# A change to a kernel

A Trainium2 kernel in raw Bass. Each change is traced through the code before it is run; then its result is given, and at the end why.

## The inputs

From the reference program:

~~~python
kernel_name = 'mk_conv_seq_d2_conv_nchw64_80d3bd'
~~~

The reference program's inputs, by name, type and shape:

~~~text
x: float32 [16, 64, 128, 128]
L0_conv_w1: float32 [64, 64, 20, 20]
L1_conv_w1: float32 [64, 64, 3, 3]
L1_conv_w2: float32 [64, 64, 3, 3]
L1_conv_bn0_g: float32 [64]
L1_conv_bn0_b: float32 [64]
L1_conv_bn0_m: float32 [64]
L1_conv_bn0_v: float32 [64]
L1_conv_bn1_g: float32 [64]
L1_conv_bn1_b: float32 [64]
L1_conv_bn1_m: float32 [64]
L1_conv_bn1_v: float32 [64]
L1_conv_bn2_g: float32 [64]
L1_conv_bn2_b: float32 [64]
L1_conv_bn2_m: float32 [64]
L1_conv_bn2_v: float32 [64]
L1_conv_prelu1_a: float32 [64]
L1_conv_prelu2_a: float32 [64]
~~~

## The kernel

This version passes the check below.

~~~python
from contextlib import ExitStack
import concourse.bass as bass
from concourse import mybir
ACT = mybir.ActivationFunctionType
ALU = mybir.AluOpType
F32 = mybir.dt.float32
F32R = mybir.dt.float32r
B, C, N, K = 16, 64, 128, 20
BP = B // 2
KE = K + 1
NF = 2 * K
NP = 2 * (K + 1)
NM = K * K
WLO, WHI = 33, 96
R = 4
EPS = 1e-5
CH = 16
XR = 4
CPP = 2 * C // CH
GI = 8
GPP = 2 * C // GI
MC = 25
NMC = NM // MC
WR = 8
MT = 100
WIDE, HALF = 128, 64
NE = 38
E0, E1, EPAD = 2, 36, 18
NEY = E1 - E0
NO = 36
G = 9
ZK = 3
JB = 7
HP = N + 2
MID0, MID1 = 36, 94
LA = 3
A_BANK, B_BANK, Z1_BANK, TURN_BANK = (0, 1, 2), 3, 4, 5
Y0_BANK, Z_BANK, Y_BANK = (7, 6, 7), (6, 7, 6, 6, 7, 6, 6, 6, 7), (7, 7, 6)
Z_PREV = (0, 0, 1, 3, 2, 4, 6, 7)
INVERSE_AT = {0: (0, 1), 1: (2,)}
CONV1_AT = {3: (0, 1), 4: (2,), 5: (3,), 6: (4, 5), 7: (6,), 8: (7, 8)}
TURN_Y_AT = {7: 0, 8: 1, 0: 2}
VS = 12
FILL = 8
def conv_seq_kernel(nc, x, wmix, wconv, pcol, prow, fwd, f2tab, bblur, cblur, ytab, lift, rowfun, ident, out):
    xs = x.rearrange("b (n i) h w -> (b n) h i w", i=CH)
    modes = nc.dram_tensor("modes", (B, NM, C), F32, kind="Internal").ap()
    with ExitStack() as ctx:
        def sem(name):
            return ctx.enter_context(nc.semaphore(name))
        def sb(name, shape, dt=F32, stack=ctx):
            return stack.enter_context(nc.sbuf_tensor(name, shape, dt))
        bank = ctx.enter_context(nc.psum_tensor("bank", [128, 8, 512], F32))
        ident_sb = sb("ident_sb", [128, 128])
        ytab_sb = sb("ytab_sb", [4 * K, WIDE])
        lift_sb = sb("lift_sb", [3 * NP, N])
        rowfun_sb = sb("rowfun_sb", [3 * NP, 3, N])
        pcol_sb = sb("pcol_sb", [128, 14])
        coef = sb("coef", [128, 18])
        w_hi = [sb(f"w_hi{l}", [128, (6, 8)[l], 128], F32R) for l in range(2)]
        w_lo = [sb(f"w_lo{l}", [128, (6, 8)[l], 128], F32R) for l in range(2)]
        yin = sb("yin", [4 * K, KE, 128])
        u = sb("u", [128, NE, NP])
        yr = sb("yr", [128, NE, NP])
        first = ExitStack()
        bblur_sb = sb("bblur_sb", [128, 3 * 10], stack=first)
        fwd_sb = sb("fwd_sb", [128, WIDE], stack=first)
        f2_sb = sb("f2_sb", [128, 2 * KE * KE + HALF], stack=first)
        cblur_sb = sb("cblur_sb", [C, WIDE], stack=first)
        prow_sb = sb("prow_sb", [128, 4, 128], stack=first)
        w_f = sb("w_f", [128, 2, 6, 128], stack=first)
        w_g = sb("w_g", [128, 8, 128], stack=first)
        var, inv, root = (sb(n, [128, 3 + 2 * 128], stack=first) for n in ("var", "inv", "root"))
        xbuf = sb("xbuf", [128, XR, CH, N], stack=first)
        tbuf = sb("tbuf", [128, 2 * C, NF], stack=first)
        hbuf = sb("hbuf", [128, BP + 2, KE * KE], stack=first)
        hblur = sb("hblur", [128, KE, KE], stack=first)
        xx = sb("xx", [128, NM * B + HALF - B], stack=first)
        wbuf = sb("wbuf", [128, WR, MC, C], stack=first)
        mixed = xbuf[0:C].rearrange("p r i w -> p (r i w)")[:, 0:B * NM].rearrange("p (b m) -> p b m", b=B)
        turned = tbuf[0:MT].rearrange("p i f -> p (i f)")[:, 0:4 * B * C].rearrange("p (g b c) -> p g b c", g=4, b=B)
        first.close()
        u_hi = sb("u_hi", [128, NE, NP], F32R)
        u_lo = sb("u_lo", [128, NE, NP], F32R)
        z = sb("z", [128, NO, 3 * NP])
        zt = sb("zt", [3 * NP, 512])
        yt = sb("yt", [3 * NP, NO // 3, 128])
        neg1 = sb("neg1", [128, 512])
        act_f = sb("act_f", [128, 4, HP])
        v_f = sb("v_f", [128, 4, 4, N // 2])
        v_hi = sb("v_hi", [128, VS + 2, 4, N // 2], F32R)
        v_lo = sb("v_lo", [128, VS + 2, 4, N // 2], F32R)
        m12 = sb("m12", [128, 4, 2, N // 2])
        pq = sb("pq", [128, 4, 2, N // 2])
        y2 = sb("y2", [128, 512])
        neg2 = sb("neg2", [128, 512])
        obuf = sb("obuf", [128, 2, C, N])
        consts_in = sem("consts_in")
        fwd_in = sem("fwd_in")
        x_in = [sem(f"x_in{s}") for s in range(XR)]
        rows_full = sem("rows_full")
        rows_out = sem("rows_out")
        modes_full = sem("modes_full")
        modes_out = sem("modes_out")
        hbuf_zeroed = sem("hbuf_zeroed")
        tap_done = sem("tap_done")
        hblur_ready = sem("hblur_ready")
        xx_ready = sem("xx_ready")
        w_in = [sem(f"w_in{s}") for s in range(WR)]
        mix_full = sem("mix_full")
        mix_out = sem("mix_out")
        turn_full = sem("turn_full")
        turn_out = sem("turn_out")
        modes_stored = sem("modes_stored")
        chain = sem("chain")
        zeroed = sem("zeroed")
        w_split = sem("w_split")
        inv_ready = sem("inv_ready")
        root_ready = sem("root_ready")
        coef_ready = sem("coef_ready")
        u_static = sem("u_static")
        yin_in = sem("yin_in")
        y_full = sem("y_full")
        u_out = sem("u_out")
        yr_out = sem("yr_out")
        u_hi_ready = sem("u_hi_ready")
        u_lo_ready = sem("u_lo_ready")
        z_full = sem("z_full")
        z_out = sem("z_out")
        zt_full = sem("zt_full")
        zt_out = sem("zt_out")
        yt_full = sem("yt_full")
        yt_out = sem("yt_out")
        z1_full = sem("z1_full")
        neg1_ready = sem("neg1_ready")
        act_ready = sem("act_ready")
        v_ready = sem("v_ready")
        v1_ready = sem("v1_ready")
        v_hi_ready = sem("v_hi_ready")
        v_lo_ready = sem("v_lo_ready")
        kept = sem("kept")
        wrapped = sem("wrapped")
        m12_full = sem("m12_full")
        m12_out = sem("m12_out")
        pq_ready = sem("pq_ready")
        conv_full = sem("conv_full")
        y2_ready = sem("y2_ready")
        act_zeroed = sem("act_zeroed")
        neg2_ready = sem("neg2_ready")
        cols_out = sem("cols_out")
        mid_ready = sem("mid_ready")
        stored = sem("stored")
        S0, SH0, B1, B2, C1, C2 = (coef[:, i:i + 1] for i in range(6))
        NC_CONST = 10
        block = ctx.enter_context(nc.Block())
        @block.sync
        def _(sp):
            def load_x(n, s):
                for half in range(2):
                    rows = slice(half * CH // 2, (half + 1) * CH // 2)
                    sp.dma_start(xbuf[:, s, rows], xs[n][:, rows]).then_inc(x_in[s], 16)
            sp.dma_start(fwd_sb[:, :], fwd).then_inc(fwd_in, 16)
            for s in range(XR):
                load_x(s, s)
            for dst, src in ((f2_sb[:, :], f2tab), (bblur_sb[:, :], bblur),
                             (cblur_sb[:, :], cblur), (ytab_sb[:, :], ytab), (lift_sb[:, :], lift),
                             (rowfun_sb[:, :, :], rowfun), (ident_sb[:, :], ident),
                             (pcol_sb[:, :], pcol), (prow_sb[:, :, :], prow), (w_f[:, :, :, :], wconv)):
                sp.dma_start(dst, src).then_inc(consts_in, 16)
            with sp.Fori(1, B * C // CH // XR) as r:
                for s in range(XR):
                    sp.wait_ge(rows_full, ((r - 1) * XR + s + 1) * (CH // GI))
                    load_x(r * XR + s, s)
            for g in range(4):
                sp.wait_ge(turn_out, 2 * g + 2)
                sp.dma_start(modes[:, g * MT:(g + 1) * MT, :].rearrange("b m c -> m b c"),
                             turned[:, g]).then_inc(modes_stored, 16)
            sp.wait_ge(modes_stored, 64)
            sp.wait_ge(zeroed, 1)
            def load_yin(b):
                src = modes[b].rearrange("(i j) c -> j i c", i=K)
                for q in range(4):
                    shift, par = q % 2, q // 2
                    sp.dma_start(yin[q * K:(q + 1) * K, shift:shift + K, par * C:(par + 1) * C],
                                 src).then_inc(yin_in, 16)
            def store(b, masked):
                sp.wait_ge(cols_out, G * b + 2 * G)
                sp.wait_ge(mid_ready, masked)
                sp.wait_ge(stored, 16 * b + 32)
                sp.dma_start(out[b].rearrange("c (t h) w -> t c (h w)", t=2),
                             obuf[:, b % 2].rearrange("p h w -> p (h w)")).then_inc(stored, 16)
            load_yin(0)
            sp.wait_ge(y_full, 3)
            load_yin(1)
            for b in range(2):
                sp.wait_ge(y_full, 3 * b + 6)
                load_yin(b + 2)
                store(b, FILL * (b + 1))
            with sp.Fori(2, B - 2) as b:
                sp.wait_ge(y_full, 3 * b + 6)
                load_yin(b + 2)
                store(b, 2 * FILL)
            store(B - 2, 2 * FILL)
            store(B - 1, 2 * FILL)
            sp.wait_ge(stored, 16 * (B + 2))
        @block.gpsimd
        def _(pool):
            pool.memset(yin[:, :, :], 0.0).then_inc(zeroed, 1)
            pool.wait_ge(modes_out, 4)
            for s in range(WR):
                pool.dma_start(wbuf[:, s], wmix[:, s * MC:(s + 1) * MC, :]).then_inc(w_in[s], 16)
            for s in range(WR):
                pool.wait_ge(mix_full, s + 1)
                pool.dma_start(wbuf[:, s], wmix[:, (s + WR) * MC:(s + WR + 1) * MC, :]).then_inc(w_in[s], 16)
            def transform(j):
                pool.wait_ge(act_ready, j + 1)
                pool.tensor_tensor(v_f[:, :, 0:4:3, :], act_f[:, :, 0:N].rearrange("p e (h s) -> p e s h", s=2),
                                   act_f[:, :, 2:2 + N].rearrange("p e (h s) -> p e s h", s=2), ALU.subtract)
                pool.tensor_tensor(v_f[:, :, 2, :], act_f[:, :, 2:2 + N:2], act_f[:, :, 1:1 + N:2],
                                   ALU.subtract).then_inc(v_ready, 1)
            def sums_and_differences(g):
                pool.wait_ge(m12_out, g + 2)
                pool.wait_ge(y2_ready, g + 3)
                pool.tensor_tensor(pq[:, :, 0], m12[:, :, 0], m12[:, :, 1], ALU.add)
                pool.tensor_tensor(pq[:, :, 1], m12[:, :, 0], m12[:, :, 1], ALU.subtract).then_inc(pq_ready, 1)
            def work(j):
                sums_and_differences(j - LA)
                transform(j)
            ahead = G + LA
            for j in range(LA):
                transform(j)
            with pool.Fori(LA, ahead) as j:
                work(j)
            for b in range(2):
                pool.wait_ge(cols_out, G * (b + 2))
                for f in range(FILL):
                    rows = slice(f * C // FILL, (f + 1) * C // FILL)
                    pool.tensor_copy(obuf[:, b, rows, MID0:MID1],
                                     obuf[:, b, rows, MID0 - 1:MID0].to_broadcast([128, C // FILL, MID1 - MID0])).then_inc(mid_ready, 1)
                    if b == 0:
                        work(ahead + f)
                if b == 0:
                    work(ahead + FILL)
            with pool.Fori(ahead + G, B * G) as j:
                work(j)
            for g in range(B * G - LA, B * G):
                sums_and_differences(g)
        @block.scalar
        def _(act):
            def rows_evac(i):
                for gi in range(GPP):
                    act.wait_ge(rows_full, GPP * i + gi + 1)
                    act.activation(tbuf[:, gi * GI:(gi + 1) * GI, :],
                                   bank[:, gi % 4, 0:GI * NF].rearrange("p (a b) -> p a b", a=GI),
                                   ACT.Copy).then_inc(rows_out, 1)
            act.wait_ge(inv_ready, 1)
            act.activation(root[:, :], inv[:, :], ACT.Sqrt).then_inc(root_ready, 1)
            with act.Fori(0, BP) as i:
                rows_evac(i)
            with act.Fori(0, NMC // WR) as q:
                for s in range(WR):
                    act.wait_ge(mix_full, q * WR + s + 1)
                    act.activation(mixed[:, :, bass.ds((q * WR + s) * MC, MC)].rearrange("p b m -> p m b"),
                                   bank[0:C, 6 + s % 2, 0:MC * B].rearrange("p (m b) -> p m b", m=MC),
                                   ACT.Copy).then_inc(mix_out, 1)
            act.wait_ge(coef_ready, 1)
            act.wait_ge(u_static, 1)
            def u_evac(b, ts):
                for t in ts:
                    act.wait_ge(y_full, 3 * b + t + 1)
                    src = bank[:, Y0_BANK[t], 0:JB * 2 * NEY].rearrange("p (j s e) -> p j s e", j=JB, s=2)
                    dst = u[:, E0:E1, :].rearrange("p e (s j) -> p j s e", s=2)[:, t * JB:(t + 1) * JB]
                    if t > 0:
                        for s in range(2):
                            last = act.activation(dst[:, :, s], src[:, :, s], ACT.Copy, scale=S0)
                    else:
                        for s in range(2):
                            act.activation(dst[:, 1:, s], src[:, 1:, s], ACT.Copy, scale=S0)
                        act.activation(dst[:, 0, 1], src[:, 0, 1], ACT.Copy, scale=S0)
                        for e0, e1 in ((0, EPAD - E0), (EPAD + 1 - E0, NEY)):
                            last = act.activation(dst[:, 0, 0, e0:e1], src[:, 0, 0, e0:e1], ACT.Identity,
                                                  scale=S0, bias=SH0)
                    last.then_inc(u_out, 1)
                if 2 in ts:
                    act.wait_ge(u_out, 3 * b + 3)
                    act.activation(u_hi[:, :, :], u[:, :, :], ACT.Copy).then_inc(u_hi_ready, 1)
            def z_evac(b, ns):
                for n in ns:
                    k, kh = n // 3, n % 3
                    act.wait_ge(z_full, 9 * b + n + 1)
                    src = bank[:, Z_BANK[n], 0:12 * NP].rearrange("p (e q) -> p e q", e=12)
                    dst = z[:, 12 * k:12 * k + 12, kh * NP:(kh + 1) * NP]
                    if kh == 1:
                        act.activation(dst[:, :, 0:1], src[:, :, 0:1], ACT.Identity, bias=B1)
                        last = act.activation(dst[:, :, 1:], src[:, :, 1:], ACT.Copy)
                    else:
                        last = act.activation(dst, src, ACT.Copy)
                    last.then_inc(z_out, 1)
            def zt_evac(b, j):
                act.wait_ge(zt_full, G * b + j + 1)
                if j % G == 4:
                    act.activation(zt[:, 0:192], bank[0:3 * NP, TURN_BANK, 0:192], ACT.Copy)
                    act.activation(zt[:, 192:320], bank[0:3 * NP, TURN_BANK, 192:320], ACT.Copy, scale=0.0)
                    last = act.activation(zt[:, 320:512], bank[0:3 * NP, TURN_BANK, 320:512], ACT.Copy)
                else:
                    last = act.activation(zt[:, :], bank[0:3 * NP, TURN_BANK, :], ACT.Copy)
                last.then_inc(zt_out, 1)
            def neg_lift(b, j):
                act.wait_ge(z1_full, G * b + j + 1)
                act.activation(neg1[:, :], bank[:, Z1_BANK, :], ACT.Relu, scale=-1.0).then_inc(neg1_ready, 1)
            def hi(b, j):
                act.wait_ge(v_ready, G * b + j + 1)
                act.wait_ge(v1_ready, G * b + j + 1)
                at = 4 * (j % 3)
                last = act.activation(v_hi[:, at:at + 4], v_f[:, :, :, :], ACT.Copy)
                if j % 3 == 0:
                    last = act.activation(v_hi[:, VS], v_f[:, 0], ACT.Copy)
                last.then_inc(v_hi_ready, 1)
            def step(b, g, more):
                if 0 <= g + LA - 1 < more:
                    hi(b, g + LA - 1)
                if g >= 0:
                    act.wait_ge(m12_full, G * b + g + 1)
                    act.activation(m12[:, :, :, :], bank[:, B_BANK, :].rearrange("p (e s h) -> p e s h", e=4, s=2),
                                   ACT.Copy).then_inc(m12_out, 1)
                if g + LA < more:
                    neg_lift(b, g + LA)
                if g + LA + 1 < more:
                    zt_evac(b, g + LA + 1)
                if g >= 0:
                    act.wait_ge(y2_ready, G * b + g + 4)
                    act.activation(neg2[:, :], y2[:, :], ACT.Relu, scale=-1.0).then_inc(neg2_ready, 1)
            u_evac(0, range(3))
            z_evac(0, range(9))
            zt_evac(0, 0)
            for g in range(-LA, 0):
                step(0, g, 2 * G)
            with act.Fori(0, B - 1) as b:
                for g in range(G):
                    step(b, g, 2 * G)
                    u_evac(b + 1, INVERSE_AT.get(g, ()))
                    z_evac(b + 1, CONV1_AT.get(g, ()))
            for g in range(G):
                step(B - 1, g, G)
        @block.vector
        def _(dve):
            steps = [0]
            def link(ins):
                steps[0] += 1
                ins.then_inc(chain, 1)
                dve.wait_ge(chain, steps[0])
            dve.memset(coef[:, 16:17], 0.0).then_inc(m12_out, 1)
            dve.memset(coef[:, 17:18], 0.0).then_inc(y2_ready, 3)
            dve.memset(coef[:, 6:7], 0.0).then_inc(modes_out, 1)
            dve.memset(coef[:, 8:9], 0.0).then_inc(cols_out, G)
            dve.memset(coef[:, 9:10], 0.0).then_inc(stored, 32)
            dve.wait_ge(consts_in, 16 * NC_CONST)
            for l in range(3):
                link(dve.tensor_scalar(var[:, l:l + 1], pcol_sb[:, 4 * l + 3:4 * l + 4], EPS, None, ALU.add))
            for l in range(2):
                link(dve.tensor_scalar(var[:, 3 + l * 128:3 + (l + 1) * 128], prow_sb[:, 2 * l + 1], EPS, None, ALU.add))
            dve.reciprocal(inv[:, :], var[:, :]).then_inc(inv_ready, 1)
            dve.wait_ge(root_ready, 1)
            link(dve.tensor_tensor(inv[:, :], root[:, :], root[:, :], ALU.mult))
            link(dve.tensor_tensor(inv[:, :], inv[:, :], var[:, :], ALU.mult))
            link(dve.tensor_scalar(inv[:, :], inv[:, :], -0.5, 1.5, ALU.mult, ALU.add))
            link(dve.tensor_tensor(root[:, :], root[:, :], inv[:, :], ALU.mult))
            for l in range(3):
                g, be, m = (pcol_sb[:, 4 * l + i:4 * l + i + 1] for i in range(3))
                s = S0 if l == 0 else coef[:, 9 + l:10 + l]
                sh = (SH0, B1, B2)[l]
                link(dve.tensor_tensor(s, root[:, l:l + 1], g, ALU.mult))
                link(dve.tensor_tensor(coef[:, 13:14], m, s, ALU.mult))
                link(dve.tensor_tensor(sh, be, coef[:, 13:14], ALU.subtract))
            for l in range(2):
                link(dve.tensor_scalar((C1, C2)[l], pcol_sb[:, 12 + l:13 + l], -1.0, 1.0, ALU.mult, ALU.add))
            link(dve.memset(u[:, :, :], 0.0))
            link(dve.memset(yr[:, :, :], 0.0))
            for e0, e1 in ((0, E0), (E1, NE)):
                link(dve.tensor_scalar(u[:, e0:e1, 0], u[:, e0:e1, 0], SH0, None, ALU.add))
                link(dve.tensor_scalar(yr[:, e0:e1, 0], yr[:, e0:e1, 0], B2, None, ALU.add))
            dve.memset(coef[:, 14:15], 0.0).then_inc(coef_ready, 1)
            dve.memset(coef[:, 15:16], 0.0).then_inc(u_static, 1)
            for l in range(2):
                link(dve.tensor_tensor(prow_sb[:, 2 * l], prow_sb[:, 2 * l], root[:, 3 + l * 128:3 + (l + 1) * 128], ALU.mult))
                for t in range(6):
                    link(dve.tensor_tensor(w_f[:, l, t], w_f[:, l, t], prow_sb[:, 2 * l], ALU.mult))
                src = w_f[:, 0]
                if l == 1:
                    src, g = w_g[:, :, :], [w_f[:, 1, 2 * k:2 * k + 2] for k in range(3)]
                    link(dve.tensor_tensor(w_g[:, 6:8], g[0], g[2], ALU.add))
                    link(dve.tensor_tensor(w_g[:, 2:4], w_g[:, 6:8], g[1], ALU.add))
                    link(dve.tensor_tensor(w_g[:, 4:6], w_g[:, 6:8], g[1], ALU.subtract))
                    link(dve.tensor_scalar(w_g[:, 2:6], w_g[:, 2:6], 0.5, None, ALU.mult))
                    link(dve.tensor_copy(w_g[:, 0:2], g[0]))
                    link(dve.tensor_scalar(w_g[:, 6:8], g[2], -1.0, None, ALU.mult))
                link(dve.tensor_copy(w_hi[l][:, :, :], src))
                dve.tensor_tensor(w_lo[l][:, :, :], src, w_hi[l][:, :, :].bitcast(F32),
                                  ALU.subtract).then_inc(w_split, 1)
            def taps(first, last):
                ds = [d for d in range(-2, 3) if (d >= 0 or not first) and (d <= 0 or not last)]
                return [(d, None) for d in ds] + [(d, s) for d in ds for s in range(2) if (d, s) not in ((-2, 0), (2, 1))]
            def spread(i, edge, done):
                dve.wait_ge(modes_full, i + 1)
                todo = taps(edge == 0, edge == 2)
                for n, (d, s) in enumerate(todo):
                    if s is None:
                        rows, from_rows, col = slice(0, 128), slice(0, 128), d + 2
                    else:
                        rows, from_rows, col = slice(s * C, (s + 1) * C), slice((1 - s) * C, (2 - s) * C), d + 7
                        dve.wait_ge(tap_done, done + todo.index((d, None)) + 1)
                    acc = hbuf[rows, i + d + 1, :]
                    last = dve.scalar_tensor_tensor(acc, bank[from_rows, 4, 0:KE * KE],
                                                    bblur_sb[rows, edge * 10 + col:edge * 10 + col + 1],
                                                    acc, ALU.mult, ALU.add)
                    last.then_inc(tap_done, 1)
                dve.wait_ge(tap_done, done + len(todo))
                dve.memset(coef[:, 7:8], 0.0).then_inc(modes_out, 1)
            def sums(t):
                dve.tensor_copy(hblur[:, :, :], hbuf[:, t + 1, :].rearrange("p (i j) -> p i j", i=KE)).then_inc(hblur_ready, 1)
                dve.wait_ge(hblur_ready, t + 1)
                v = xx[:, 0:NM * B].rearrange("p (i j b) -> p i j b", i=K, b=B)
                for s in range(2):
                    h = hblur[s * C:(s + 1) * C]
                    a, n = h[:, 0:K, 0:K], h[:, K:0:-1, K:0:-1]
                    dve.tensor_tensor(v[0:C, :, :, t * 2 + s], a, n, ALU.add)
                    last = dve.tensor_tensor(v[C:2 * C, :, :, t * 2 + s], a, n, ALU.subtract)
                last.then_inc(xx_ready, 1)
                dve.wait_ge(xx_ready, t + 1)
            dve.memset(xx[:, NM * B:], 0.0)
            dve.memset(hbuf[:, :, :], 0.0).then_inc(hbuf_zeroed, 1)
            dve.wait_ge(hbuf_zeroed, 1)
            n_first, n_mid = len(taps(True, False)), len(taps(False, False))
            spread(0, 0, 0)
            spread(1, 1, n_first)
            with dve.Fori(2, BP - 1) as i:
                spread(i, 1, i * n_mid + (n_first - n_mid))
                sums(i - 2)
            spread(BP - 1, 2, n_first + (BP - 2) * n_mid)
            for t in range(BP - 3, BP):
                sums(t)
            for n in range(8):
                g, half = n // 2, n % 2
                dve.wait_ge(turn_full, n + 1)
                dve.tensor_copy(turned[:, g, half * 8:half * 8 + 8, :],
                                bank[0:MT, n % 4, :].rearrange("p (b c) -> p b c", b=8)).then_inc(turn_out, 1)
            dve.wait_ge(modes_stored, 64)
            dve.memset(act_f[:, :, 0:1], 0.0)
            dve.memset(act_f[:, :, HP - 1:HP], 0.0).then_inc(act_zeroed, 1)
            def yr_evac(b, ts):
                for t in ts:
                    dve.wait_ge(u_out, 3 * b + t + 1)
                    src = bank[:, Y0_BANK[t], 0:JB * 2 * NEY].rearrange("p (j s e) -> p j s e", j=JB, s=2)
                    dst = yr[:, E0:E1, :].rearrange("p e (s j) -> p j s e", s=2)[:, t * JB:(t + 1) * JB]
                    if t > 0:
                        last = dve.tensor_copy(dst, src)
                    else:
                        dve.tensor_copy(dst[:, 1:], src[:, 1:])
                        dve.tensor_copy(dst[:, 0, 1], src[:, 0, 1])
                        last = dve.tensor_scalar(dst[:, 0, 0], src[:, 0, 0], B2, None, ALU.add)
                    last.then_inc(yr_out, 1)
            def u_split(b):
                dve.wait_ge(u_hi_ready, b + 1)
                dve.tensor_tensor(u_lo[:, :, :], u[:, :, :], u_hi[:, :, :].bitcast(F32),
                                  ALU.subtract).then_inc(u_lo_ready, 1)
            def prelu1(b, j):
                dve.wait_ge(neg1_ready, G * b + j + 1)
                if j > 0 or not isinstance(b, int):
                    dve.wait_ge(v_ready, G * b + j)
                    dve.wait_ge(v1_ready, G * b + j)
                dve.scalar_tensor_tensor(act_f[:, :, 1:1 + N], neg1[:, :].rearrange("p (e h) -> p e h", e=4), C1,
                                         bank[:, Z1_BANK, :].rearrange("p (e h) -> p e h", e=4),
                                         ALU.mult, ALU.add).then_inc(act_ready, 1)
                dve.wait_ge(act_ready, G * b + j + 1)
                dve.tensor_tensor(v_f[:, :, 1, :], act_f[:, :, 1:1 + N:2], act_f[:, :, 2:2 + N:2],
                                  ALU.add).then_inc(v1_ready, 1)
            def lo(b, j):
                dve.wait_ge(v_hi_ready, G * b + j + 1)
                at = 4 * (j % 3)
                last = dve.tensor_tensor(v_lo[:, at:at + 4], v_f[:, :, :, :], v_hi[:, at:at + 4].bitcast(F32), ALU.subtract)
                if j % 3 == 0:
                    last = dve.tensor_tensor(v_lo[:, VS], v_f[:, 0], v_hi[:, VS].bitcast(F32), ALU.subtract)
                last.then_inc(v_lo_ready, 1)
            def yt_evac(b, t):
                dve.wait_ge(yt_full, 3 * b + t + 1)
                dve.tensor_copy(yt[:, 4 * t:4 * t + 4, :], bank[0:3 * NP, Y_BANK[t], :].rearrange(
                    "p (q c) -> p q c", q=4)).then_inc(yt_out, 1)
            def sum2(b, g):
                dve.wait_ge(pq_ready, G * b + g + 1)
                dve.wait_ge(conv_full, G * b + g + 1)
                dve.wait_ge(cols_out, G * b + g + G)
                dve.tensor_tensor(y2[:, :].rearrange("p (e h s) -> p e s h", e=4, s=2), pq[:, :, :, :],
                                  bank[:, A_BANK[g % 3], :].rearrange("p (e s h) -> p e s h", e=4, s=2),
                                  ALU.add).then_inc(y2_ready, 1)
            def columns(b, g):
                dve.wait_ge(neg2_ready, G * b + g + 1)
                if g == 0:
                    dve.wait_ge(stored, 16 * (b + 1))
                e = 4 * g + 1
                runs = [(e, 4)] if g != 4 else [(e, 1), (e + 2, 2)]
                for e0, ne in runs:
                    w0 = 2 * e0 + 92 if e0 < EPAD else 2 * (e0 - EPAD - 1)
                    q = (e0 - e) * N
                    for par in range(2):
                        rows = slice(par * C, (par + 1) * C)
                        for half in range(2):
                            cols = slice(half * 64, half * 64 + 64)
                            sneg, spos = (v[rows, q:q + ne * N].rearrange("p (e h) -> p e h", e=ne)[:, :, cols]
                                          for v in (neg2, y2))
                            dst = obuf[half * C:(half + 1) * C, b % 2, :, w0 + par:w0 + par + 2 * ne - 1:2]
                            last = dve.scalar_tensor_tensor(dst.rearrange("p h e -> p e h"), sneg,
                                                            C2[rows, :], spos, ALU.mult, ALU.add)
                last.then_inc(cols_out, 1)
            def step(b, g, more):
                if g > 0:
                    columns(b, g - 1)
                if 0 <= g + LA - 1 < more:
                    lo(b, g + LA - 1)
                if g in (0, G):
                    yt_evac(b + g // G, TURN_Y_AT[0])
                elif g in TURN_Y_AT and more > G:
                    yt_evac(b + 1, TURN_Y_AT[g])
                if g + LA < more:
                    prelu1(b, g + LA)
                if g >= 0:
                    sum2(b, g)
            dve.wait_ge(act_zeroed, 1)
            yr_evac(0, range(3))
            u_split(0)
            yt_evac(0, 0)
            yt_evac(0, 1)
            for g in range(-LA, 0):
                step(0, g, 2 * G)
            dve.wait_ge(v_lo_ready, 1)
            dve.tensor_copy(v_lo[:, VS + 1], v_lo[:, 0])
            dve.tensor_copy(v_hi[:, VS + 1], v_hi[:, 0]).then_inc(kept, 1)
            step(0, 0, 2 * G)
            with dve.Fori(0, B - 1) as b:
                yr_evac(b + 1, INVERSE_AT[0])
                for g in range(1, G + 1):
                    step(b, g, 2 * G)
                    if g == 1:
                        yr_evac(b + 1, INVERSE_AT[1])
                    elif g == 2:
                        u_split(b + 1)
            for g in range(1, G):
                if g == G - 2:
                    dve.wait_ge(kept, 1)
                    dve.tensor_copy(v_lo[:, VS], v_lo[:, VS + 1])
                    dve.tensor_copy(v_hi[:, VS], v_hi[:, VS + 1]).then_inc(wrapped, 1)
                step(B - 1, g, G)
            columns(B - 1, G - 1)
        @block.tensor
        def _(pe):
            pe.wait_ge(fwd_in, 16)
            def forward(i):
                for c in range(CPP):
                    s = c % XR
                    pe.wait_ge(x_in[s], 32 * (i * (CPP // XR) + c // XR + 1))
                    for half in range(CH // GI):
                        gi = c * (CH // GI) + half
                        if gi >= 4:
                            pe.wait_ge(rows_out, GPP * i + gi - 3)
                        for q in range(GI):
                            last = pe.matmul(bank[:, gi % 4, q * NF:q * NF + WIDE], xbuf[:, s, half * GI + q, :],
                                             fwd_sb[:, :], start=True, stop=True)
                        last.then_inc(rows_full, 1)
                pe.wait_ge(consts_in, 16 * NC_CONST)
                pe.wait_ge(rows_out, GPP * (i + 1))
                pe.wait_ge(modes_out, i + 1)
                for s in range(2):
                    for e in range(KE):
                        for f in range(2):
                            at = (f * KE + e) * KE
                            last = pe.matmul(bank[s * C:(s + 1) * C, 4, e * KE:e * KE + HALF],
                                             tbuf[:, s * C:(s + 1) * C, f * K + e % K],
                                             f2_sb[:, at:at + HALF], start=f == 0, stop=f == 1)
                last.then_inc(modes_full, 1)
            with pe.Fori(0, BP) as i:
                forward(i)
            pe.wait_ge(xx_ready, BP)
            with pe.Fori(0, NMC // WR) as q:
                for s in range(WR):
                    pe.wait_ge(w_in[s], 16 * (q + 1))
                    if s >= 2:
                        pe.wait_ge(mix_out, q * WR + s - 1)
                    for m in range(MC):
                        last = pe.matmul(bank[0:C, 6 + s % 2, m * B:m * B + HALF], wbuf[:, s, m, :],
                                         xx[:, bass.ds(((q * WR + s) * MC + m) * B, HALF)], start=True, stop=True)
                    last.then_inc(mix_full, 1)
                pe.wait_ge(mix_out, q * WR + WR)
            for n in range(8):
                g, half = n // 2, n % 2
                if n >= 4:
                    pe.wait_ge(turn_out, n - 3)
                for q in range(8):
                    wide = WIDE if q < 7 else C
                    last = pe.matmul(bank[0:MT, n % 4, q * C:q * C + wide],
                                     mixed[:, half * 8 + q, g * MT:(g + 1) * MT], cblur_sb[:, 0:wide],
                                     start=True, stop=True)
                last.then_inc(turn_full, 1)
            def inverse_w(b, ts):
                for t in ts:
                    if t == 0:
                        pe.wait_ge(yin_in, 64 * (b + 1))
                        if not isinstance(b, int):
                            pe.wait_ge(z_out, 9 * b)
                    elif t == 1:
                        if not isinstance(b, int):
                            pe.wait_ge(yt_out, 3 * b)
                    else:
                        pe.wait_ge(yr_out, 3 * b + 1)
                    for q in range(JB):
                        wide = WIDE if q < JB - 1 else 2 * NEY
                        last = pe.matmul(bank[:, Y0_BANK[t], q * 2 * NEY:q * 2 * NEY + wide],
                                         yin[:, t * JB + q, :], ytab_sb[:, 0:wide], start=True, stop=True)
                    last.then_inc(y_full, 1)
            def conv1(b, ns):
                for n in ns:
                    k, kh = n // 3, n % 3
                    if n == 0:
                        pe.wait_ge(yr_out, 3 * b + 3)
                        pe.wait_ge(u_hi_ready, b + 1)
                        pe.wait_ge(u_lo_ready, b + 1)
                    if n == 8:
                        pe.wait_ge(yt_out, 3 * b + 2)
                    elif n >= 2:
                        pe.wait_ge(z_out, 9 * b + Z_PREV[n])
                    terms = [(w, v, t) for t in range(2) for w, v in ((w_hi[0], u_hi), (w_hi[0], u_lo), (w_lo[0], u_hi))]
                    for m, (w, v, t) in enumerate(terms):
                        last = pe.matmul(bank[:, Z_BANK[n], 0:12 * NP], w[:, 2 * kh + t, :],
                                         v[:, 12 * k + t:12 * k + t + 12, :], start=m == 0, stop=m == len(terms) - 1)
                    last.then_inc(z_full, 1)
            def turn_z(b, j):
                pe.wait_ge(z_out, 9 * b + 3 * (j // 3) + 3)
                if j > 0 or not isinstance(b, int):
                    pe.wait_ge(zt_out, G * b + j)
                for q in range(4):
                    last = pe.transpose(bank[0:3 * NP, TURN_BANK, q * 128:(q + 1) * 128],
                                        z[:, 4 * (j % G) + q, :], ident_sb[:, :])
                last.then_inc(zt_full, 1)
            def turn_y(b, t):
                if t == 1:
                    pe.wait_ge(yt_out, 3 * b + 1)
                else:
                    pe.wait_ge(z_out, 9 * b + (5 if t == 0 else 8))
                for q in range(4):
                    e = E0 - 1 + 3 * (4 * t + q)
                    last = pe.transpose(bank[0:3 * NP, Y_BANK[t], q * 128:(q + 1) * 128],
                                        yr[:, e:e + 3, :], ident_sb[:, :])
                last.then_inc(yt_full, 1)
            def lift_rows(b, j):
                pe.wait_ge(zt_out, G * b + j + 1)
                if j > 0 or not isinstance(b, int):
                    pe.wait_ge(act_ready, G * b + j)
                for q in range(4):
                    last = pe.matmul(bank[:, Z1_BANK, q * N:(q + 1) * N], zt[:, q * 128:(q + 1) * 128],
                                     lift_sb[:, :], start=True, stop=True)
                last.then_inc(z1_full, 1)
            def conv2(b, g, more, part):
                halves = {m: bank[:, bk, :].rearrange("p (e s h) -> p e s h", e=4, s=2)[:, :, s]
                          for m, bk, s in ((0, A_BANK[g % 3], 0), (3, A_BANK[g % 3], 1), (1, B_BANK, 0), (2, B_BANK, 1))}
                def products(ms, t):
                    at = 4 * (g % 3) + t
                    for m in ms:
                        for k, (w, v) in enumerate(((w_hi[1], v_hi), (w_hi[1], v_lo), (w_lo[1], v_hi))):
                            last = pe.matmul(halves[m], w[:, 2 * m + t, :], v[:, at:at + 4, m, :],
                                             start=t == 0 and k == 0 and m == ms[0],
                                             stop=t == 1 and k == 2 and m == 2)
                    return last
                if part == 1:
                    pe.wait_ge(y2_ready, G * b + g + 1)
                    for t in range(2):
                        products((0, 3), t)
                    if g % 3 == 0:
                        pe.wait_ge(yt_out, 3 * b + g // 3 + 1)
                    for q in range(4):
                        n = 4 * g + q
                        last = pe.matmul(bank[:, A_BANK[g % 3], q * N:(q + 1) * N], yt[:, n // 3, :],
                                         rowfun_sb[:, n % 3, :], start=False, stop=q == 3)
                    last.then_inc(conv_full, 1)
                    return
                pe.wait_ge(v_lo_ready, G * b + g + 1)
                pe.wait_ge(m12_out, G * b + g + 1)
                products((1, 2), 0)
                if g + 1 < more:
                    pe.wait_ge(v_lo_ready, G * b + g + 2)
                else:
                    pe.wait_ge(wrapped, 1)
                products((1, 2), 1).then_inc(m12_full, 1)
            def step(b, g, more):
                if g >= 0:
                    conv2(b, g, more, 0)
                if g == 0:
                    turn_y(b, TURN_Y_AT[0])
                elif g in TURN_Y_AT and more > G:
                    turn_y(b + 1, TURN_Y_AT[g])
                if g + LA < more:
                    lift_rows(b, g + LA)
                if g + LA + 1 < more:
                    turn_z(b, g + LA + 1)
                if g >= 0:
                    conv2(b, g, more, 1)
            pe.wait_ge(w_split, 2)
            inverse_w(0, range(3))
            conv1(0, range(6))
            turn_y(0, 0)
            conv1(0, (6,))
            turn_y(0, 1)
            conv1(0, (7, 8))
            turn_z(0, 0)
            for g in range(-LA, 0):
                step(0, g, 2 * G)
            with pe.Fori(0, B - 1) as b:
                for g in range(G):
                    step(b, g, 2 * G)
                    inverse_w(b + 1, INVERSE_AT.get(g, ()))
                    conv1(b + 1, CONV1_AT.get(g, ()))
            for g in range(G):
                step(B - 1, g, G)
def tables():
    import numpy as np
    r = np.arange(-R, R + 1, dtype=np.float32)
    kern = np.exp(-0.5 * (r / 1.0) ** 2)
    kern = (kern / kern.sum()).astype(np.float32).astype(np.float64)
    def blur_matrix(n):
        m = np.zeros((n, n))
        for i in range(n):
            for d in range(2 * R + 1):
                m[i, min(max(i + d - R, 0), n - 1)] += kern[d]
        return m
    pos = np.arange(N)
    ang = 2 * np.pi / N
    k = np.arange(K)
    ke = np.arange(KE) % K
    fwd = np.concatenate([np.cos(ang * pos[:, None] * k), np.sin(ang * pos[:, None] * k)], 1)
    cw, sw = np.cos(ang * pos[:, None] * ke), np.sin(ang * pos[:, None] * ke)
    cw1, sw1 = np.cos(ang * (pos[:, None] + 1) * ke), np.sin(ang * (pos[:, None] + 1) * ke)
    ca, sa = np.cos(ang * ke)[None, :, None], np.sin(ang * ke)[None, :, None]
    f2 = np.stack([cw[:, None] - sa * cw1[:, None] - ca * sw1[:, None],
                   -sw[:, None] - ca * cw1[:, None] + sa * sw1[:, None]], 1)
    bb, mb = np.zeros((2, C, 3, 10)), blur_matrix(B)
    for edge, i in enumerate((0, 3, BP - 1)):
        for d in range(-2, 3):
            if 0 <= i + d < BP:
                for s in range(2):
                    bb[s, :, edge, d + 2] = mb[2 * (i + d) + s, 2 * i + s]
                    bb[s, :, edge, d + 7] = mb[2 * (i + d) + s, 2 * i + 1 - s]
    bb = bb.reshape(128, 30)
    cb = blur_matrix(C).T
    blur = blur_matrix(N)
    j = np.arange(KE)
    rc, rs = blur @ np.cos(ang * pos[:, None] * j), blur @ np.sin(ang * pos[:, None] * j)
    funs = np.concatenate([rc, rs], 1).T
    lift = np.zeros((3, NP, N))
    lift[0, :, 1:] = funs[:, :-1]
    lift[1] = funs
    lift[2, :, :-1] = funs[:, 1:]
    rowfun = np.zeros((3, NP, 3, N))
    for q in range(3):
        rowfun[q, :, q] = np.concatenate([funs[:, 0::2], funs[:, 1::2]], 1)
    rowfun = rowfun.reshape(3 * NP, 3, N)
    keep = ((pos < WLO) | (pos >= WHI)).astype(np.float64)
    scale = 0.5 / (N * N)
    rc, rs = rc * keep[:, None] * scale, rs * keep[:, None] * scale
    yt = np.zeros((4 * K, 2, NEY))
    for e in range(E0, E1):
        if e == EPAD:
            continue
        for par in range(2):
            w = (2 * e + 92 if e < EPAD else 2 * (e - EPAD - 1)) + par
            at = 2 * K * par
            yt[at:at + K, 0, e - E0] = rc[w, :K]
            yt[at + K:at + 2 * K, 0, e - E0] = -rs[w, 1:]
            yt[at:at + K, 1, e - E0] = -rs[w, :K]
            yt[at + K:at + 2 * K, 1, e - E0] = -rc[w, 1:]
    fwd = np.pad(fwd, ((0, 0), (0, WIDE - NF)))
    f2 = np.pad(f2.reshape(N, 2 * KE * KE), ((0, 0), (0, HALF)))
    cb = np.pad(cb, ((0, 0), (0, WIDE - C)))
    out = dict(fwd=fwd, f2tab=f2, bblur=bb, cblur=cb, ytab=np.pad(yt.reshape(4 * K, 2 * NEY), ((0, 0), (0, WIDE - 2 * NEY))),
               lift=lift.reshape(3 * NP, N), rowfun=rowfun, ident=np.eye(128))
    return {n: np.ascontiguousarray(a.astype(np.float32)) for n, a in out.items()}
def kernel(**inputs):
    import numpy as _np
    import concourse.bacc as _bacc
    from concourse import mybir as _mybir
    from concourse.bass_utils import run_bass_kernel_spmd as _run
    a = {n: _np.asarray(v) for n, v in inputs.items()}
    w0 = a["L0_conv_w1"]
    neg = (-_np.arange(K)) % K
    w0n = w0[:, :, neg][:, :, :, neg]
    wmix = _np.concatenate([w.transpose(0, 2, 3, 1).reshape(C, NM, C) for w in (w0, w0n)], 0)
    wconv = _np.zeros((2, 3, 2, 2, C, 2, C), _np.float32)
    for l, name in enumerate(("L1_conv_w1", "L1_conv_w2")):
        wt = a[name].transpose(2, 3, 1, 0)
        for t in range(2):
            for pi in range(2):
                for po in range(2):
                    kw = 2 * t + pi - po
                    if 0 <= kw <= 2:
                        wconv[l, :, t, pi, :, po, :] = wt[:, kw]
    wconv = wconv.transpose(3, 4, 0, 1, 2, 5, 6).reshape(128, 2, 6, 128)
    cols = [a[f"L1_conv_bn{l}_{p}"] for l in range(3) for p in "gbmv"] + [a["L1_conv_prelu1_a"], a["L1_conv_prelu2_a"]]
    pcol = _np.tile(_np.stack(cols, 1), (2, 1))
    rows = _np.stack([a["L1_conv_bn1_g"], a["L1_conv_bn1_v"], a["L1_conv_bn2_g"], a["L1_conv_bn2_v"]])
    prow = _np.tile(_np.tile(rows, (1, 2))[None], (128, 1, 1))
    host = dict(x=a["x"], wmix=wmix, wconv=wconv, pcol=pcol, prow=prow, **tables())
    nc = _bacc.Bacc("TRN2", target_bir_lowering=False, num_devices=1)
    arrays, args = {}, {}
    for name, v in host.items():
        v = _np.ascontiguousarray(v)
        arrays[f"in_{name}_dram"] = v
        args[name] = nc.dram_tensor(f"in_{name}_dram", v.shape, _mybir.dt.from_np(v.dtype), kind="ExternalInput").ap()
    args["out"] = nc.dram_tensor("out_0_dram", (B, C, N, N), F32, kind="ExternalOutput").ap()
    conv_seq_kernel(nc, **args)
    r = _run(nc, [arrays], core_ids=[0])
    return r.results[0]["out_0_dram"]
~~~

## The check

Each version is built for the chip and then run in the instruction-level simulator with its race detector on. The run must end, and the outputs must be finite and agree with the reference within bounds. A version can fail by a data race, a semaphore race, a deadlock, NaN or inf, wrong values, a read of memory that it has not written, or a refusal by the build. The simulator fills memory that was never written with NaN and refuses most reads of bytes that still belong to an earlier tile. The race detector takes semaphore waits and drains, with what follows from them, as order. Queue order serves between TensorE's matmuls and transposes, except in the row-tile case below; on another engine it does not order a compute instruction's write after an earlier compute instruction's read, whatever the distance. It also counts as data races, when nothing orders them, two engines on one PSUM bank and 32-partition quadrant, reads included; two matmuls from different row tiles of one tiling mode into one bank and quadrant; and two Pool instructions in which different Q7 cores both read or both write the same 16 partitions, the cores being counted from each operand's start partition. A wait on an engine's compute instruction covers its earlier compute instructions. Most reads of SBUF or PSUM bytes last written under another tensor's name are refused, padding included.

## Change 1, to the kernel above

~~~diff
--- before.py
+++ after.py
@@ -162,20 +162,23 @@
             sp.dma_start(fwd_sb[:, :], fwd).then_inc(fwd_in, 16)
             for s in range(XR):
                 load_x(s, s)
+            def reload_x(r):
+                for s in range(XR):
+                    sp.wait_ge(rows_full, ((r - 1) * XR + s + 1) * (CH // GI))
+                    load_x(r * XR + s, s)
+            reload_x(1)
             for dst, src in ((f2_sb[:, :], f2tab), (bblur_sb[:, :], bblur),
                              (cblur_sb[:, :], cblur), (ytab_sb[:, :], ytab), (lift_sb[:, :], lift),
                              (rowfun_sb[:, :, :], rowfun), (ident_sb[:, :], ident),
                              (pcol_sb[:, :], pcol), (prow_sb[:, :, :], prow), (w_f[:, :, :, :], wconv)):
                 sp.dma_start(dst, src).then_inc(consts_in, 16)
-            with sp.Fori(1, B * C // CH // XR) as r:
-                for s in range(XR):
-                    sp.wait_ge(rows_full, ((r - 1) * XR + s + 1) * (CH // GI))
-                    load_x(r * XR + s, s)
-            for g in range(4):
-                sp.wait_ge(turn_out, 2 * g + 2)
-                sp.dma_start(modes[:, g * MT:(g + 1) * MT, :].rearrange("b m c -> m b c"),
-                             turned[:, g]).then_inc(modes_stored, 16)
-            sp.wait_ge(modes_stored, 64)
+            with sp.Fori(2, B * C // CH // XR) as r:
+                reload_x(r)
+            for n in range(8):
+                half, g = n // 4, n % 4
+                sp.wait_ge(turn_out, n + 1)
+                sp.dma_start(modes[half * 8:half * 8 + 8, g * MT:(g + 1) * MT, :].rearrange("b m c -> m b c"),
+                             turned[:, g, half * 8:half * 8 + 8]).then_inc(modes_stored, 16)
             sp.wait_ge(zeroed, 1)
             def load_yin(b):
                 src = modes[b].rearrange("(i j) c -> j i c", i=K)
@@ -189,7 +192,9 @@
                 sp.wait_ge(stored, 16 * b + 32)
                 sp.dma_start(out[b].rearrange("c (t h) w -> t c (h w)", t=2),
                              obuf[:, b % 2].rearrange("p h w -> p (h w)")).then_inc(stored, 16)
+            sp.wait_ge(modes_stored, 64)
             load_yin(0)
+            sp.wait_ge(modes_stored, 128)
             sp.wait_ge(y_full, 3)
             load_yin(1)
             for b in range(2):
@@ -206,8 +211,9 @@
         @block.gpsimd
         def _(pool):
             pool.memset(yin[:, :, :], 0.0).then_inc(zeroed, 1)
-            pool.wait_ge(modes_out, 4)
             for s in range(WR):
+                if s % 2 == 0:
+                    pool.wait_ge(modes_out, 2 + s // 2)
                 pool.dma_start(wbuf[:, s], wmix[:, s * MC:(s + 1) * MC, :]).then_inc(w_in[s], 16)
             for s in range(WR):
                 pool.wait_ge(mix_full, s + 1)
@@ -253,9 +259,10 @@
                     act.activation(tbuf[:, gi * GI:(gi + 1) * GI, :],
                                    bank[:, gi % 4, 0:GI * NF].rearrange("p (a b) -> p a b", a=GI),
                                    ACT.Copy).then_inc(rows_out, 1)
+            rows_evac(0)
             act.wait_ge(inv_ready, 1)
             act.activation(root[:, :], inv[:, :], ACT.Sqrt).then_inc(root_ready, 1)
-            with act.Fori(0, BP) as i:
+            with act.Fori(1, BP) as i:
                 rows_evac(i)
             with act.Fori(0, NMC // WR) as q:
                 for s in range(WR):
@@ -330,7 +337,9 @@
                 if g >= 0:
                     act.wait_ge(y2_ready, G * b + g + 4)
                     act.activation(neg2[:, :], y2[:, :], ACT.Relu, scale=-1.0).then_inc(neg2_ready, 1)
-            u_evac(0, range(3))
+            u_evac(0, (0, 1))
+            act.wait_ge(modes_stored, 128)
+            u_evac(0, (2,))
             z_evac(0, range(9))
             zt_evac(0, 0)
             for g in range(-LA, 0):
@@ -440,13 +449,10 @@
             for t in range(BP - 3, BP):
                 sums(t)
             for n in range(8):
-                g, half = n // 2, n % 2
+                g, half = n % 4, n // 4
                 dve.wait_ge(turn_full, n + 1)
                 dve.tensor_copy(turned[:, g, half * 8:half * 8 + 8, :],
                                 bank[0:MT, n % 4, :].rearrange("p (b c) -> p b c", b=8)).then_inc(turn_out, 1)
-            dve.wait_ge(modes_stored, 64)
-            dve.memset(act_f[:, :, 0:1], 0.0)
-            dve.memset(act_f[:, :, HP - 1:HP], 0.0).then_inc(act_zeroed, 1)
             def yr_evac(b, ts):
                 for t in ts:
                     dve.wait_ge(u_out, 3 * b + t + 1)
@@ -524,8 +530,11 @@
                     prelu1(b, g + LA)
                 if g >= 0:
                     sum2(b, g)
+            yr_evac(0, range(3))
+            dve.wait_ge(modes_stored, 128)
+            dve.memset(act_f[:, :, 0:1], 0.0)
+            dve.memset(act_f[:, :, HP - 1:HP], 0.0).then_inc(act_zeroed, 1)
             dve.wait_ge(act_zeroed, 1)
-            yr_evac(0, range(3))
             u_split(0)
             yt_evac(0, 0)
             yt_evac(0, 1)
@@ -590,7 +599,7 @@
                     last.then_inc(mix_full, 1)
                 pe.wait_ge(mix_out, q * WR + WR)
             for n in range(8):
-                g, half = n // 2, n % 2
+                g, half = n % 4, n // 4
                 if n >= 4:
                     pe.wait_ge(turn_out, n - 3)
                 for q in range(8):
~~~

### Trace

1. The hunks, in order.
 - SP: `reload_x` is defined, and `reload_x(1)` is hoisted above the constant loads; the `Fori` now starts at 2. This touches `xbuf`, `x_in`, `rows_full` and `consts_in`.
 - SP: four `modes` stores become eight, half-batch major. This touches `turned`, `modes`, `turn_out` and `modes_stored` (total now 128).
 - SP: `wait_ge(modes_stored, 64)` stands before `load_yin(0)`, and 128 before `load_yin(1)`.
 - Pool: the single `modes_out >= 4` becomes 2, 3, 4, 5 over the eight `wbuf` slots.
 - ACT: `rows_evac(0)` moves before `inv_ready`; the `Fori` starts at 1.
 - ACT: `u_evac(0, ...)` is split around a wait for 128.
 - DVE and PE: the turn order becomes `g, half = n % 4, n // 4`. DVE also does `yr_evac(0)` before its wait for 128 and the `act_f` memsets.

2. Hoisted reload: can SP block for ever before it issues the constants? `reload_x(1)` waits for `rows_full` at 2, 4, 6 and 8.
 - PE in `forward(0)` reaches gi = 7 needing `rows_out >= gi - 3`, that is 4.
 - ACT now runs `rows_evac(0)` first, with no wait on `inv_ready`, so it supplies those counts.
 - PE's `consts_in` wait comes after all sixteen gi. Chunks 4 to 7 need the reloads, which are issued before the constants. SP then issues the ten constant loads and `consts_in` reaches 160.
 - DVE computes `inv`, ACT gets `inv_ready` and returns `root`. No cycle forms here.

3. Reload counts: B*C//CH//XR = 1024/16/4 = 16, so r = 1 plus 2..15 covers chunks 4 to 63. A slot's second load is issued after `rows_full` shows that its chunk was consumed, and PE counted `x_in[s] >= 32` before that. Hence `x_in[s]` rounds are ordered. This closes.

4. ACT ordering: `rows_evac(1)` overwrites `tbuf`, which PE's modes matmuls for i = 0 read. It waits for `rows_full >= 17`, which PE raises only after those matmuls, and a wait on an engine's compute instruction covers its earlier compute instructions. The square root reads `inv` after `inv_ready`, and DVE waits for `root_ready`. Closed.

5. Pool: `modes_out` starts at 1 from the DVE memset, and each `spread` adds 1. Thresholds 2 to 5 are met by i = 0 to 3. The `wbuf` slots have no earlier writer in the printed code, and each slot has its own `w_in[s]`. The second round waits for `mix_full >= s + 1`, which follows PE's wait on `w_in[s]`. No fault.

6. Turn order: for n = 0..3, half = 0 and g = 0..3; for n = 4..7, half = 1. PE reads `mixed[:, half * 8 + q, ...]`, DVE writes `turned[:, g, half * 8:half * 8 + 8]`, and SP stores the same pair after `turn_out >= n + 1`. Banks n % 4 are reused from n = 4 behind `turn_out >= n - 3`. The store shapes are [100, 8, 64] on both sides. Data placement agrees.

7. The stores' counting: SP runs
 `sp.wait_ge(turn_out, n + 1)` then `sp.dma_start(modes[half * 8:half * 8 + 8, ...` with `.then_inc(modes_stored, 16)`, for n = 0 to 7.
 All eight are issued before `sp.wait_ge(zeroed, 1)` and `sp.wait_ge(modes_stored, 64)`. Is the 64 necessarily made by n = 0..3?
 - Store n = 4 is issued once `turn_out >= 5`. That comes from DVE's fifth copy, which needs PE's fifth turn, which needs `turn_out >= 1`. None of DVE, PE or SP waits on `modes_stored` within this stretch.
 - So stores 0 to 7 can be in flight together on one semaphore, with up to 128 increments pending when SP reaches the wait for 64.

8. Does same-queue issue order fix which increments arrive? The Trainium skill's DMA page says that completion is not FIFO per issuing engine. It warns that when DMAs in flight share a semaphore, a later one's early engine completions can fill the count of an earlier one. With 100 partitions on the `turned` side, a store uses at most 10 engines, and the sequencer posts the remaining increments at once, without waiting for data. As one example, if each store takes 10 engines, eight stores contribute 8 * 6 = 48 immediately; 16 more from any of them reach 64. The threshold can pass while stores 0..3 are incomplete.

9. What depends on it: `load_yin(0)` reads `modes[0]`, all 400 modes, written by n = 0..3 (half 0, g = 0..3). Its only order after those writes is the wait for 64. The later wait for 128 is on SP after `load_yin(0)` is issued, so it protects only `load_yin(1)` onward. The earlier form waited once for the full total of all its stores, so no mixing was possible; here an intermediate total is tested while later increments are outstanding. This is a wait that different increments can meet. The consequent unordered DRAM read is a second view of the same fault.

10. Remaining waits: ACT and DVE wait for 128, the full total, which only all eight stores can make.
 - ACT does t = 0 and 1 of `u_evac` into `u`, which lies outside the `first` stack. It then waits for 128 before `u_hi` may land on reused space.
 - DVE's `yr_evac(0)` writes only `yr`, also outside that stack. Its third part needs `u_out >= 3`, which follows ACT's wait.
 - PE's t = 2 turn needs `yr_out >= 1`, given by DVE after `u_out >= 1`, before any wait for 128. SP reaches its stores freely. No deadlock.

11. Memsets of `act_f`: they follow DVE's own wait for 128, and `act_zeroed` gates what follows on DVE. Pool reads `act_f` only after `act_ready`, raised by DVE after `act_zeroed`. Closed.

12. Weighing: the layout, the turn permutation and the reordered startup hold. The fault is `sp.wait_ge(modes_stored, 64)`, with eight unordered stores feeding one semaphore. It is structural, present whatever the actual timing, since nothing holds stores 4..7 back until 0..3 have landed. The forecast is a semaphore race at that wait, ranked ahead of the data race on `modes[0]` that it entails.

Verdict before the run: it fails with a semaphore race (chance of passing: 6 in 100).

### Result

The version failed with a semaphore race.

~~~text
SemaphoreRace: SP (I-180) waits for semaphore $126 modes_stored >= 64, which can be met by SP (I-163) (incremented it to 16), SP (I-165) (incremented it to 32), SP (I-167) (incremented it to 48), SP (I-169) (incremented it to 64) and also by SP (I-171) (incremented it to 80), SP (I-173) (incremented it to 96), SP (I-175) (incremented it to 112), SP (I-177) (incremented it to 128): on hardware the wait may pass after either.
~~~

## Trying a fix

Steps 7 to 9 found this: the wait for `modes_stored >= 64` (I-180) can be met by I-163 to I-169, the half 0 stores, or I-171 to I-177, the half 1 stores. Each half needs its own semaphore, so every wait tests a full total without holding stores back.

~~~diff
--- before.py
+++ after.py
@@ -112,4 +112,5 @@
         turn_full = sem("turn_full")
         turn_out = sem("turn_out")
+        first_stored = sem("first_stored")
         modes_stored = sem("modes_stored")
         chain = sem("chain")
@@ -179,5 +180,5 @@
                 sp.wait_ge(turn_out, n + 1)
                 sp.dma_start(modes[half * 8:half * 8 + 8, g * MT:(g + 1) * MT, :].rearrange("b m c -> m b c"),
-                             turned[:, g, half * 8:half * 8 + 8]).then_inc(modes_stored, 16)
+                             turned[:, g, half * 8:half * 8 + 8]).then_inc((first_stored, modes_stored)[half], 16)
             sp.wait_ge(zeroed, 1)
             def load_yin(b):
@@ -193,7 +194,7 @@
                 sp.dma_start(out[b].rearrange("c (t h) w -> t c (h w)", t=2),
                              obuf[:, b % 2].rearrange("p h w -> p (h w)")).then_inc(stored, 16)
+            sp.wait_ge(first_stored, 64)
+            load_yin(0)
             sp.wait_ge(modes_stored, 64)
-            load_yin(0)
-            sp.wait_ge(modes_stored, 128)
             sp.wait_ge(y_full, 3)
             load_yin(1)
@@ -339,5 +340,5 @@
                     act.activation(neg2[:, :], y2[:, :], ACT.Relu, scale=-1.0).then_inc(neg2_ready, 1)
             u_evac(0, (0, 1))
-            act.wait_ge(modes_stored, 128)
+            act.wait_ge(modes_stored, 64)
             u_evac(0, (2,))
             z_evac(0, range(9))
@@ -532,5 +533,5 @@
                     sum2(b, g)
             yr_evac(0, range(3))
-            dve.wait_ge(modes_stored, 128)
+            dve.wait_ge(modes_stored, 64)
             dve.memset(act_f[:, :, 0:1], 0.0)
             dve.memset(act_f[:, :, HP - 1:HP], 0.0).then_inc(act_zeroed, 1)
~~~

Each semaphore now receives exactly four increments of 16, and every wait asks for all 64. ACT and DVE no longer count the first half directly, but both reach their waits through `y_full`, `yin_in` and `load_yin(0)`, which follows `first_stored >= 64`, so reuse of `turned` stays ordered. The added semaphore should fit. The main risk is a data race in the reordered startup that the semaphore race hid; the recounted startup shows none. Chance of passing: 88 in 100.

The patched version passed the check.

The pass confirms that separate full totals remove the race, and it bears out the forecast that the reordered startup hid no second fault; the patched version was not run on a chip. The patch cures the fault. The half-0 and half-1 stores may still overlap, and `load_yin(0)` still starts without waiting for half 1, so nothing of the change is given up. ACT and DVE keep their order after half 0 through `y_full`.

## Why change 1 failed

The Trainium skill's DMA page gives the rule: DMA completion is not FIFO per issuing engine, and increments of a later transfer can fill a count meant for an earlier one. Before the change, 64 was the full total of four stores, so no subset could reach it.

A chip would be exposed too: the page reports stale data from a shared semaphore of this kind, and `load_yin(0)` could read rows of `modes[0]` not yet written. That was not run on a chip.

The trace in hindsight. Steps 7 to 9 decided it. Step 8's recount holds: 100 partitions give k = 10, so each store posts 6 increments at once, eight stores post 48, and 16 more reach 64. That schedule is an example, not run.

The result settles the wait itself. Step 9's second fault, the unordered read of `modes[0]`, was not named by the message. The patched version does not have it, since `first_stored` at 64 needs all four half-0 stores. It keeps the startup reorder, the turn permutation and the early reload, and its pass is consistent with steps 2 to 6 and 11, and with step 10's finding of no deadlock.

To carry over. When a wait asks for less than the total of the DMAs that share its semaphore, check whether each increment not meant by that wait is ordered after the wait, or after the increments that the wait counts. If one is ordered after neither, the count does not say which data landed.
